# A change to a kernel

A Trainium2 kernel in raw Bass. Each change is traced through the code before it is run; then its result is given, and at the end why.

## The inputs

The reference program's inputs, by name, type and shape:

~~~text
x: float32 [8, 128, 256]
ctx_2048: float32 [8, 128, 256]
mask_BxS2_bk0: bool [8, 128]
L0_attn_W_attn: float32 [256, 768]
L0_attn_W_proj: float32 [256, 256]
L0_attn_lambda_q1: float32 [256]
L0_attn_lambda_k1: float32 [256]
L0_attn_lambda_q2: float32 [256]
L0_attn_lambda_k2: float32 [256]
L0_xattn_W_fc: float32 [256, 256]
L0_xattn_b_fc: float32 [256]
L0_xattn_W_q: float32 [256, 256]
L0_xattn_b_q: float32 [256]
L0_xattn_W_k: float32 [256, 256]
L0_xattn_b_k: float32 [256]
L0_xattn_W_v: float32 [256, 256, 1, 1]
L0_xattn_b_v: float32 [256]
L0_ffn_ln1_w: float32 [256]
L0_ffn_ln2_w: float32 [256]
L0_ffn_kv_d_w: float32 [256, 64]
L0_ffn_q_d_w: float32 [256, 64]
L0_ffn_k_u_w: float32 [64, 128]
L0_ffn_v_u_w: float32 [64, 256]
L0_ffn_q_u_w: float32 [64, 128]
L0_ffn_rope_k_w: float32 [256, 128]
L0_ffn_rope_q_w: float32 [64, 128]
L0_ffn_o_w: float32 [256, 256]
L0_ffn_sh_gate: float32 [256, 128]
L0_ffn_sh_up: float32 [256, 128]
L0_ffn_sh_down: float32 [128, 256]
L0_ffn_r_gate: float32 [7, 256, 128]
L0_ffn_r_up: float32 [7, 256, 128]
L0_ffn_r_down: float32 [7, 128, 256]
L0_ffn_router_w: float32 [256, 7]
L0_ffn_router_b: float32 [7]
L1_attn_Wq: float32 [256, 256]
L1_attn_Wk: float32 [256, 256]
L1_attn_Wv: float32 [256, 256]
L1_attn_Wo: float32 [256, 256]
L1_attn_gamma: float32 [16]
L1_attn_beta: float32 [16]
L1_ffn_router_w: float32 [64, 256]
L1_ffn_gate_up_proj: float32 [64, 128, 256]
L1_ffn_down_proj: float32 [64, 256, 64]
L1_ffn_shared_gate_w: float32 [64, 256]
L1_ffn_shared_up_w: float32 [64, 256]
L1_ffn_shared_down_w: float32 [256, 64]
L1_ffn_shared_expert_gate_w: float32 [1, 256]
~~~

## The kernel

This version passes the check below. Parts that the changes do not touch are left out, as marked.

~~~python
from contextlib import ExitStack
import numpy as np
import concourse.bass as bass
from concourse import mybir
F32 = mybir.dt.float32
BF16 = mybir.dt.bfloat16
F32R = mybir.dt.float32r
I32 = mybir.dt.int32
U8 = mybir.dt.uint8
ALU = mybir.AluOpType
ACT = mybir.ActivationFunctionType
AX_X = mybir.AxisListType.X
P = 128
NB = 8
D = 256
KC = D // P
# ... lines 17 to 22 left out
E0, E1 = 8, 65
# ... lines 24 to 28 left out
WEIGHTS = {
# ... lines 30 to 32 left out
    "w_rt0": KC * E0,
    "w1_qk": KC * 512, "w1_v": KC * D, "w1_o": KC * D, "w_rt1": KC * E1,
    "cols": 16,
}
ROWS = {"lam": 4 * D, "bv": D, "rb": E0, "gb": 2 * HD}
# ... lines 38 to 44 left out
def build(nc, t_in, out):
    Phase.total = {}
    common = {"xcur": 1, "xt_ps": 1, "xt_sb": 1}
    attn = dict(common, qk_ps=1, v_ps=1, va_sb=1, mv_sb=2, s_ps=2, o_ps=1, rec=1, o_sb=1,
                z_sb=1)
# ... lines 50 to 56 left out
    ROUTE0 = Phase("route0", dict(common, ht_m=1, ht_h=1, ht=1, lg_ps=1, lg_sb=1))
    RULE0 = Phase("rule0", dict(lg_e=1, r1=1, r2=1, r3=8, r4=1, r5=1, r6=1, cb=1, cbt_ps=2, cbt_sb=2), turns=1)
    MOE0 = Phase("moe0", dict(z_sb=8, bst=8, bag=8, bve=2, bpw=2, x_out=8), turns=1)
    ATTN1 = Phase("attn1", dict(attn, **norm, fm_g=1, fm_b=1, fm_s=1, fm_c=1, fm_q=1, fm_v=1, fm_e=1, fm_p=1, fm_r=1, fm_y=1, yt_ps=1,
                                k_a=1, qk_a=1, sub=2, exp=2, ze=1, **proj))
    XATTN1 = Phase("xattn1", dict(common, s_ps=1, mxr=1, mx=1, exp=1, pt_ps=1, pt_a=1, pr_ps=1, rec=1, rv=1,
                                  z_sb=1, bst=1, bag=1, bve=1, bpw=1, x_out=1))
    ROUTE1 = Phase("route1", dict(common, ht_m=1, ht_h=1, ht=1, lg_ps=1, lg_sb=1))
    RULE1 = Phase("rule1", dict(lg_e=1, r1=8, r2=1, r3=1, r4=1, r5=1, r6=1, r7=1, cb=1, cbt_ps=2, cbt_sb=2), turns=1)
    MOE1 = Phase("moe1", dict(z_sb=8, bst=8, bag=8, bve=2, bpw=2, x_out=8), turns=1)
    ctx = ExitStack()
    with ctx:
        def sb(name, shape, dt=F32):
            return ctx.enter_context(nc.sbuf_tensor(name, shape, dt))
        def sem(name):
            return ctx.enter_context(nc.semaphore(name))
# ... lines 73 to 80 left out
        R = {n: sb("row_" + n, [P, c]) for n, c in ROWS.items()}
# ... lines 82 to 95 left out
        xT = sb("xT", [P, KC, P])
# ... lines 97 to 127 left out
        lg0, lg1 = sb("lg0", [P, NB, E0]), sb("lg1", [P, NB, E1])
# ... lines 129 to 133 left out
        ex = sb("ex", [P, NB, E1])
        es = sb("es", [P, NB, 64])
        rsm = sb("rsm", [P, 4, NB])
        cbs0, cbs1 = sb("cbs0", [P, NB, E0]), sb("cbs1", [P, NB, E1])
        cbT = sb("cbT", [E1, NB, P])
# ... lines 139 to 149 left out
        S = ctx.enter_context(nc.psum_tensor("S", [P, 2048], F32))
        T = [ctx.enter_context(nc.psum_tensor(f"T{k}", [P, 512], F32)) for k in range(2)]
        M = ctx.enter_context(nc.psum_tensor("M", [P, 512], F32))
        OB = ctx.enter_context(nc.psum_tensor("OB", [P, 512], F32))
# ... lines 154 to 158 left out
        sems = {n: sem("s_" + n) for n in names}
        s_x0, s_x1, s_ctxt, s_ctx, s_cst, s_row = sem("s_x0"), sem("s_x1"), sem("s_ctxt"), sem("s_ctx"), sem("s_cst"), sem("s_row")
        s_w = {n: sem("s_w_" + n) for n in ("a", "b", "c", "d", "e")}
        s_mk, s_mk2 = sem("s_mk"), sem("s_mk2")
        s_init, s_pinit, s_lam, s_lame = sem("s_init"), sem("s_pinit"), sem("s_lam"), sem("s_lame")
        s_cbd, s_out = [sem("s_cbd0"), sem("s_cbd1")], sem("s_out")
        s_blk = [sem("s_blk0"), sem("s_blk1")]
        s_wb = [sem("s_wb0"), sem("s_wb1")]
        s_bm, s_bh, s_bl = sem("s_bm"), sem("s_bh"), sem("s_bl")
        s_hm, s_hh, s_hl = sem("s_hm"), sem("s_hh"), sem("s_hl")
        s_gu, s_sil, s_h0, s_hid, s_dn = sem("s_gu"), sem("s_sil"), sem("s_h0"), sem("s_hid"), sem("s_dn")
        WGROUP = {"w0_qk": "a", "w0_v": "a", "w0_o": "a", "wx_fc": "b", "wx_q": "b", "wx_k": "b", "wx_v": "b",
                  "cols": "b", "wm_lat": "c", "wm_kx": "c", "wm_kr": "c", "wm_up": "c", "wm_qr": "c", "wm_o": "c",
                  "w_rt0": "d", "w1_qk": "e", "w1_v": "e", "w1_o": "e", "w_rt1": "e"}
        NW = {g: 16 * sum(1 for v in WGROUP.values() if v == g) for g in "abcde"}
        def wait(eng, ph, s, i, k=0, past=False):
            per = ph.fires.get(s, 0)
            if per == 0 and (k or not (isinstance(i, int) or past)):
                return
            if per == 0:
                i = 0
            v = ph.base.get(s, 0) + per * i + k
            if isinstance(v, int) and v <= 0:
                return
            eng.wait_ge(sems[s], v)
        s_apart = {"dve": sem("s_apart_dve"), "pool": sem("s_apart_pool"), "act": sem("s_apart_act")}
        def apart(eng, who):
# ... lines 186 to 191 stand in the diff
            return W["cols"][:, c:c + 1]
        XT_SCALE = {"mla0": 0, "route0": 2}
        QB, KB, FB = 4, 6, 8
        D0 = nc.dram_tensor("route0_w", (E0, NB * P), F32, kind="Internal").ap()
        D1 = nc.dram_tensor("route1_w", (E1, NB * P), F32, kind="Internal").ap()
        block = ctx.enter_context(nc.Block())
        MOES = {
            "moe0": dict(ph=MOE0, prev=ROUTE0, rule=RULE0, w=t_in["blocks0"], dram=D0, cols=E0, n=8, scale=0.125, u0=0, dmas=1),
            "moe1": dict(ph=MOE1, prev=ROUTE1, rule=RULE1, w=t_in["blocks1"], dram=D1, cols=E1, n=33, scale=1.0, u0=16, dmas=2),
        }
        BEFORE = {"moe0": 0, "moe1": MOES["moe0"]["n"] // 2 * MOES["moe0"]["dmas"]}
        def spread_in(name, k):
            m = MOES[name]
            return (BEFORE[name] + m["dmas"] * k) * 16 if isinstance(k, int) else k * (16 * m["dmas"]) + 16 * BEFORE[name]
        def landed(name, k):
            k0 = MOES[name]["u0"] // 4
            return (k0 + k) * 16 if isinstance(k, int) else k * 16 + 16 * k0
        @block.sync
        def _(sp):
            sp.dma_start(CONST[:, :], t_in["consts"]).then_inc(s_cst, 16)
            sp.dma_start(X[:, 0:2, :], t_in["x"].rearrange("b t d -> t b d")[:, 0:2, :]).then_inc(s_x0, 16)
            def weights(g):
                for n, gg in WGROUP.items():
                    if gg == g:
                        sp.dma_start(W[n][:, :], t_in[n]).then_inc(s_w[g], 16)
            weights("a")
            for n in ROWS:
                sp.dma_start(R[n][:, :], t_in["row_" + n].to_broadcast([P, ROWS[n]])).then_inc(s_row, 16)
# ... lines 220 to 228 left out
            def moe(name, which):
                m = MOES[name]
                dr, u0, n_blocks = m["dram"], m["u0"], m["n"]
                def load_w(n, slot):
                    src = m["w"][n] if isinstance(n, int) else m["w"][bass.ds(n, 1), :, :]
                    sp.dma_start(blk[slot][:, :], src).then_inc(s_blk[slot], 16)
                def load_b(n, slot):
                    def spread(e, p0, np_):
                        row = dr[e:e + 1, :] if isinstance(e, int) else dr[bass.ds(e, 1), :]
                        sp.dma_start(wb[slot][p0:p0 + np_, :], row.to_broadcast([np_, NB * P])).then_inc(s_wb[slot], 16)
                    first = isinstance(n, int) and n == 0
                    if which == 0:
                        spread(E0 - 1 if first else n - 1, 0, P)
                    else:
                        spread(E1 - 1 if first else n * 2 - 2, 0, 64)
                        spread(E1 - 1 if first else n * 2 - 1, 64, 64)
# ... lines 245 to 289 left out
        def walk(turn, eng, rule=None, experts=None, last=None):
            for name, chain in (("moe0", [ATTN0, XATTN0, MLA0, ROUTE0]), ("moe1", [ATTN1, XATTN1, ROUTE1])):
# ... lines 292 to 307 left out
        def _(pool):
# ... lines 309 to 314 left out
            pool.memset(cbs0[:, :, E0 - 1:E0], 1.0).then_inc(s_pinit, 1)
# ... lines 316 to 322 left out
            def a0(ph, i):
                if "rms_p" in ph.fires:
                    power(ph, i, "rms_e", "rms_p", rms[:, 2:3], rms[:, 1:2])
            def a1(ph, i, old):
                if ph in (ROUTE0, ROUTE1):
                    wait(pool, ph, "ht_m", i, 1)
                    wait(pool, ph, "xt_sb", i, 1)
                    dst = HTl[:, :, i, :] if isinstance(i, int) else HTl[:, :, bass.ds(i, 1), :]
                    apart(pool, "pool")
                    pool.tensor_tensor(dst, xT[:, :, :], xm[:, :, :], ALU.subtract).then_inc(sems["ht"], 1)
                    return
                if ph in (ATTN1, XATTN1):
# ... lines 335 to 337 left out
                if old and ph in (ATTN0, XATTN0):
                    d2(*old)
                masked(ph, i, 1)
            def e(ph, i):
                if ph is XATTN0:
                    if isinstance(i, int) and i == 0:
# ... lines 344 to 347 left out
                    pool.tensor_tensor(at(X, i), at(X, i), R["bv"][:, :], ALU.add).then_inc(sems["xbv"], 1)
            def d2(ph, i):
                if "bve" in ph.fires:
                    power(ph, i, "bve", "bpw", rstd[:, :], bve[:, :])
                if ph is MLA0:
                    power(ph, i, "hms", "hpw", hrm[:, 2:3], hrm[:, 1:2])
                    wait(pool, ph, "hpw", i, 1)
                    apart(pool, "pool")
                    pool.tensor_tensor(at(H, i), z[:, :], hrm[:, 2:3].to_broadcast([P, D]), ALU.mult).then_inc(sems["hn"], 1)
# ... lines 357 to 368 left out
            def experts(m, name):
                b0 = m["u0"] // 2
                def split(n, slot, k):
                    pool.wait_ge(s_bm, n + (b0 + 1))
                    if not isinstance(n, int) or n + b0 >= 2:
# ... lines 374 to 381 left out
            def turn(now, before, after, old):
                if old and not (now and now[0] in (ATTN0, XATTN0)):
                    d2(*old)
# ... lines 385 to 387 left out
                if after:
                    a0(*after)
# ... lines 390 to 392 left out
        def _(act):
# ... lines 394 to 396 left out
            def wait_src(ph, i):
                before = {"xattn0": ATTN0, "mla0": XATTN0, "attn1": MOE0, "xattn1": ATTN1, "route1": XATTN1}
                if ph is ATTN0:
                    act.wait_ge(s_x0, 16)
                    if not isinstance(i, int) or i >= 2:
                        act.wait_ge(s_x1, 16)
                if ph.name in before:
                    if ph is ATTN1:
                        act.wait_ge(sems["x_out"], MOE0.base["x_out"] + 1 + i)
                    else:
                        wait(act, before[ph.name], "x_out", i, 1)
                if ph is ROUTE0:
                    wait(act, MLA0, "hn", i, 1)
            def tokens(ph, i):
                wait_src(ph, i)
                wait(act, ph, "xt_ps", i)
                if "rms_e" in ph.fires:
                    wait(act, ph, "rms_e", i)
                    apart(act, "act")
                    act.activation(junk_a[:, :], at(X, i), ACT.Square,
                                   accum_out=rms[:, 0:1]).then_inc(sems["xc0"], 1)
                else:
                    apart(act, "act")
                    act.activation(xcur[:, :], at(H if ph is ROUTE0 else X, i), ACT.Copy).then_inc(sems["xcur"], 1)
            def scaled(ph, i):
                if "rms_e" in ph.fires:
                    wait(act, ph, "rms_p", i, 1)
                    apart(act, "act")
                    act.activation(xcur[:, :], at(X, i), ACT.Copy,
                                   scale=rms[:, 2:3]).then_inc(sems["xcur"], 1)
            def a0(ph, i):
# ... lines 428 to 433 stand in the diff
                        wait(act, ph, "ht", i)
                    wait(act, ph, "ht_m", i)
                    for k in range(KC):
                        c_ = XT_SCALE[ph.name] + k
                        ins = act.activation(xT[:, k, :], src[:, k, :], ACT.Copy, scale=col(c_))
                    ins.then_inc(sems["xt_sb"], 1)
                else:
                    wait(act, ph, "ht", i)
                    wait(act, ph, "ht_m", i)
                    act.activation(xT[:, :, :], src, ACT.Copy).then_inc(sems["xt_sb"], 1)
            def a1(ph, i):
                first = isinstance(i, int) and i == 0
                if first:
                    act.wait_ge(s_pinit, N_INIT)
                t0 = T[0][:, :].rearrange("p (k t) -> p k t", t=P)
                t1 = T[1][:, :].rearrange("p (k t) -> p k t", t=P)
                if ph in (ROUTE0, ROUTE1):
                    return
                if ph is XATTN1:
                    return
                if ph is ATTN1:
                    return
                if ph in (ATTN0, XATTN0):
                    wait(act, ph, "qk_ps", i, 1)
                    wait(act, ph, "mv_sb", i)
                    wait(act, ph, "s_ps", i)
                    if ph is ATTN0:
                        if first:
# ... lines 462 to 475 left out
            def e(ph, i):
# ... lines 477 to 482 left out
                if ph is MLA0:
                    wait(act, ph, "lat_ps", i, 1)
                    wait(act, ph, "v_ps", i)
                    act.activation(latT[:, :], M[:, 256:256 + P], ACT.Copy).then_inc(sems["lat_sb"], 1)
# ... lines 487 to 490 left out
            def values(ph, i):
                if ph in (ROUTE0, ROUTE1):
                    wait(act, ph, "ht_m", i, 1)
                    dst = HTh[:, :, i, :] if isinstance(i, int) else HTh[:, :, bass.ds(i, 1), :]
# ... lines 495 to 500 left out
                dst = VA[:, i, :, 0:HD] if isinstance(i, int) else VA[:, bass.ds(i, 1), :, 0:HD]
                act.activation(dst, M[:, 256:512].rearrange("p (h d) -> p h d", h=NH), ACT.Copy).then_inc(sems["va_sb"], 1)
# ... lines 503 to 512 left out
            def b(ph, i, h):
                if ph in (ROUTE0, ROUTE1) or ph is XATTN1 and h:
                    return
                if ph is XATTN1:
# ... lines 517 to 533 left out
            def c(ph, i, part):
                if ph in (ROUTE0, ROUTE1):
                    return
                if ph is XATTN1:
# ... lines 538 to 547 left out
            def d1(ph, i):
                if "ot_ps" in ph.fires:
                    wait(act, ph, "ot_ps", i, 1)
                    act.activation(OT[:, :, :], M[:, 0:D], ACT.Copy).then_inc(sems["ot_sb"], 1)
            def rule(ph):
                if ph is RULE0:
                    n = E0
                    wait(act, ROUTE0, "lg_sb", NB)
                    act.activation(ex[:, :, 0:E0], lg0[:, :, :], ACT.Exp, scale=-1.0).then_inc(sems["lg_e"], 1)
                else:
                    n = E1
                    wait(act, ph, "r3", 0, 1)
                    act.activation(ex[:, :, 0:64], sel[:, :, :], ACT.Exp)
                    act.activation(ex[:, :, 64:65], lg1[:, :, 64:65], ACT.Exp, scale=-1.0).then_inc(sems["lg_e"], 1)
                for h, bank in enumerate((OB, T[0])):
# ... lines 563 to 565 left out
            def experts(m, name):
                u0, b0 = m["u0"], m["u0"] // 2
                def split(n, slot, k):
                    act.wait_ge(s_bm, n + (b0 + 1))
                    if not isinstance(n, int) or n + b0 >= 2:
                        act.wait_ge(s_dn, n * 2 + (2 * b0 - 2))
                    act.activation(blkh[slot][:, :], blkm[:, :], ACT.Copy).then_inc(s_bh, 1)
                def high(half, u):
                    act.wait_ge(s_hm, u + 1)
                    if not isinstance(u, int) or u >= 2:
                        act.wait_ge(s_dn, u - 1)
                    act.activation(hidh[half][:, :], hidm[half][:, :], ACT.Copy).then_inc(s_hh, 1)
                def unit(half, u, slot, k):
                    act.wait_ge(s_gu, u + 1)
                    if not isinstance(u, int) or u >= 2:
# ... lines 581 to 584 left out
            def turn(now, before, after, old):
# ... lines 586 to 590 left out
                if before:
                    c(*before, 0)
                    b(*before, 1)
# ... lines 594 to 597 left out
                if before:
                    c(*before, 1)
                if after:
                    scaled(*after)
                    a0(*after)
# ... lines 603 to 610 left out
                if before:
                    d1(*before)
            walk(turn, act, rule, experts)
        @block.vector
        def _(dve):
# ... lines 616 to 619 left out
            lr = R["lam"][:, :].rearrange("p (a n) -> p a n", a=4)
            for j in range(2):
                if j:
                    dve.wait_ge(s_lam, 1)
                dve.tensor_tensor_reduce(out=junk[:, :], in0=lr[:, 2 * j, :], in1=lr[:, 2 * j + 1, :], scale=1.0,
                                         scalar=0.0, op0=ALU.mult, op1=ALU.add,
# ... lines 626 to 630 left out
            dve.tensor_scalar(lam[:, 5:6], lam[:, 4:5], 0.2, -c8, ALU.add, ALU.mult).then_inc(s_init, 1)
            dve.wait_ge(s_init, 3)
            dve.scalar_tensor_tensor(qscale[:, :], in0=CONST[:, C_SEL + 1:C_SEL + 2], scalar=lam[:, 5:6],
                                     in1=CONST[:, C_SEL:C_SEL + 1], op0=ALU.mult, op1=ALU.add).then_inc(s_lam, 1)
            def a0(ph, i):
                if "rms_e" in ph.fires:
                    wait(dve, ph, "xc0", i, 1)
                    wait(dve, ph, "rms_p", i)
                    dve.tensor_scalar(rms[:, 1:2], rms[:, 0:1], 1.0 / D, EPS, ALU.mult, ALU.add).then_inc(sems["rms_e"], 1)
            def reference_features(ph, i):
                if ph is XATTN0:
                    wait(dve, ph, "rn_ps", i, 1)
                    wait(dve, ph, "xbv", i, 1)
                    dve.tensor_tensor(at(X, i), M[:, 0:D], at(X, i), ALU.add).then_inc(sems["x_ref"], 1)
            def a1(ph, i):
                if ph is MLA0:
                    for s, tb, cc, dst in ((1, T[1], C_SIN, rope2), (0, T[0], C_COS, rope1)):
                        wait(dve, ph, "qk_ps" if s == 0 else "rot_ps", i, 1)
                        dve.tensor_tensor(dst[:, :, :], tb[:, :].rearrange("p (k t) -> p k t", t=P),
                                          CONST[:, cc:cc + P].unsqueeze(1).to_broadcast([P, 2 * KC, P]),
                                          ALU.mult).then_inc(sems["rope_a" if s == 0 else "rope_b"], 1)
                    wait(dve, ph, "rope_a", i, 1)
                    wait(dve, ph, "rope_b", i, 1)
                    wait(dve, ph, "mv_sb", i)
                    wait(dve, ph, "s_ps", i)
                    dve.tensor_tensor(raw[:, :, :], rope1[:, KC:2 * KC, :], rope2[:, KC:2 * KC, :],
                                      ALU.add).then_inc(sems["k_sb"], 1)
                    for r_, rows in enumerate(HALVES):
                        ins = dve.tensor_tensor(stat[rows, :, r_, :], rope1[rows, 0:KC, :], rope2[rows, 0:KC, :], ALU.add)
                    ins.then_inc(sems["q_sb"], 1)
                if ph in (ROUTE0, ROUTE1):
                    wait(dve, ph, "xt_sb", i, 1)
                    wait(dve, ph, "ht_h", i)
                    wait(dve, ph, "ht", i)
                    dve.tensor_scalar(xm[:, :, :].bitcast(I32), xT[:, :, :].bitcast(I32), HIGH, None,
# ... lines 666 to 674 stand in the diff
                src = T[0][:, :].rearrange("p (h d) -> p h d", d=HD)
                def g(c_):
                    return R["gb"][:, c_ * HD:c_ * HD + HD].unsqueeze(1).to_broadcast([P, 2 * NH, HD])
                def per_head(k):
                    return fms[:, k, :].unsqueeze(2).to_broadcast([P, 2 * NH, HD])
                if part == 0:
                    wait(dve, ph, "qk_ps", i, 1)
                    wait(dve, ph, "fm_q", i)
                    wait(dve, ph, "yt_ps", i)
                    dve.tensor_tensor(fm1[:, :, :], src, g(0), ALU.mult).then_inc(sems["fm_g"], 1)
                    wait(dve, ph, "fm_g", i, 1)
                    dve.tensor_tensor(fm2[:, :, :], fm1[:, :, :], g(1), ALU.add).then_inc(sems["fm_b"], 1)
                    wait(dve, ph, "fm_b", i, 1)
                    dve.tensor_reduce(fms[:, 0, :], fm2[:, :, :], AX_X, ALU.add).then_inc(sems["fm_s"], 1)
                    wait(dve, ph, "fm_s", i, 1)
                    dve.scalar_tensor_tensor(fm1[:, :, :], in0=per_head(0), scalar=-1.0 / HD, in1=fm2[:, :, :],
                                             op0=ALU.mult, op1=ALU.add).then_inc(sems["fm_c"], 1)
                if part == 1:
                    wait(dve, ph, "fm_q", i, 1)
                    dve.tensor_reduce(fms[:, 1, :], fm2[:, :, :], AX_X, ALU.add).then_inc(sems["fm_v"], 1)
                    wait(dve, ph, "fm_v", i, 1)
                    dve.tensor_scalar(fms[:, 2, :], fms[:, 1, :], 1.0 / HD, EPS, ALU.mult, ALU.add).then_inc(sems["fm_e"], 1)
                if part == 2:
                    wait(dve, ph, "fm_p", i, 1)
                    dve.reciprocal(fms[:, 0, :], fms[:, 3, :]).then_inc(sems["fm_r"], 1)
# ... lines 700 to 706 left out
            def rule0(ph):
                dve.wait_ge(s_pinit, N_INIT)
                wait(dve, ph, "lg_e", 0, 1)
                dve.tensor_scalar(es[:, :, 0:7], ex[:, :, 0:7], 1.0, None, ALU.add).then_inc(sems["r1"], 1)
# ... lines 711 to 717 left out
                dve.tensor_tensor(rsm[:, 0, :], m8[:, :, 0], m8[:, :, 1], ALU.add).then_inc(sems["r4"], 1)
# ... lines 719 to 723 left out
                dve.tensor_tensor(sel[:, :, 0:E0], p16[:, :, 0:E0], rep0[:, :, 0:E0], ALU.subtract).then_inc(sems["r6"], 1)
                wait(dve, ph, "r6", 0, 1)
                dve.tensor_tensor(cbs0[:, :, 0:E0 - 1], sel[:, :, 0:E0 - 1],
                                  rsm[:, 1, :].unsqueeze(2).to_broadcast([P, NB, E0 - 1]), ALU.mult).then_inc(sems["cb"], 1)
            def rule1(ph):
                wait(dve, ROUTE1, "lg_sb", NB)
                for i in range(NB):
                    dve.max(m8[:, i, :], lg1[:, i, 0:64]).then_inc(sems["r1"], 1)
                wait(dve, ph, "r1", 0, NB)
                for i in range(NB):
                    ins = dve.match_replace(rep1[:, i, :], m8[:, i, :], lg1[:, i, 0:64], -3e38)
                ins.then_inc(sems["r2"], 1)
                dve.tensor_tensor(sel[:, :, :], lg1[:, :, 0:64], m8[:, :, 0:1].to_broadcast([P, NB, 64]),
# ... lines 737 to 739 left out
                dve.tensor_tensor(sel[:, :, :], lg1[:, :, 0:64], rep1[:, :, :], ALU.not_equal).then_inc(sems["r4"], 1)
                dve.tensor_scalar(rsm[:, 2, :], ex[:, :, 64], 1.0, None, ALU.add)
# ... lines 742 to 745 left out
                dve.tensor_reduce(rsm[:, 0, :], es[:, :, :], AX_X, ALU.add).then_inc(sems["r6"], 1)
# ... lines 747 to 751 left out
            def b(ph, i, h, after):
                if ph in (ROUTE0, ROUTE1):
                    return
                if ph is XATTN1:
                    if h:
                        return
                    if isinstance(i, int) and i == 0:
# ... lines 759 to 780 left out
            def c(ph, i, part):
                if ph in (ROUTE0, ROUTE1):
                    return
                if ph is XATTN1:
# ... lines 785 to 787 left out
                    wait(dve, ph, "z_sb", i)
                    dve.reciprocal(recm[:, 1:2], recm[:, 0:1]).then_inc(sems["rec"], 1)
                    wait(dve, ph, "rec", i, 1)
                    v = VALID[:, i:i + 1] if isinstance(i, int) else VALID[:, bass.ds(i, 1)]
                    dve.tensor_tensor(recm[:, 2:3], recm[:, 1:2], v, ALU.mult).then_inc(sems["rv"], 1)
                    return
                if part == 0:
                    if ph is not ATTN1:
                        wait(dve, ph, "pt_ps", i, 2)
                        dve.tensor_copy(PT[:, 4:8, :], T[0][:, :]).then_inc(sems["pt_d"], 1)
                    return
                ob = OB[:, 0:NH * (HD + 1)].rearrange("p (h d) -> p h d", h=NH)
                wait(dve, ph, "o_ps", i, 1)
                den = ob[:, :, HD:HD + 1]
                if ph is ATTN1:
                    dve.tensor_scalar(mx[:, :], den, EPS, None, ALU.add).then_inc(sems["ze"], 1)
                    wait(dve, ph, "ze", i, 1)
                    den = mx[:, :]
                dve.reciprocal(rec[:, :], den).then_inc(sems["rec"], 1)
                wait(dve, ph, "rec", i, 1)
                wait(dve, ph, "z_sb", i)
                dve.tensor_tensor(O[:, :].rearrange("p (h d) -> p h d", h=NH), ob[:, :, 0:HD],
                                  rec[:, :].unsqueeze(2).to_broadcast([P, NH, HD]), ALU.mult).then_inc(sems["o_sb"], 1)
            def layernorm(ph, i):
                wait(dve, ph, "z_sb", i, 1)
                dve.bn_stats(bst[:, :], z[:, :]).then_inc(sems["bst"], 1)
                wait(dve, ph, "bst", i, 1)
                apart(dve, "dve")
# ... lines 816 to 824 stand in the diff
                if ph in (ROUTE0, ROUTE1):
                    return
                wait(dve, ph, "x_out", i)
                if ph is XATTN0:
                    wait(dve, ph, "o_sb", i, 1)
                    dve.tensor_tensor(z[:, :], O[:, :], at(X, i), ALU.add).then_inc(sems["z_sb"], 1)
                elif ph is XATTN1:
                    wait(dve, ph, "pr_ps", i, 1)
                    wait(dve, ph, "rv", i, 1)
                    dve.scalar_tensor_tensor(z[:, :], in0=OB[:, 0:D], scalar=recm[:, 2:3], in1=at(X, i),
                                             op0=ALU.mult, op1=ALU.add).then_inc(sems["z_sb"], 1)
                elif ph is ATTN0:
                    wait(dve, ph, "pr_ps", i, 1)
                    dve.scalar_tensor_tensor(z[:, :], in0=OB[:, 0:D], scalar=OUT0, in1=at(X, i),
                                             op0=ALU.mult, op1=ALU.add).then_inc(sems["z_sb"], 1)
                elif ph is MLA0:
                    wait(dve, ph, "pr_ps", i, 1)
                    wait(dve, ph, "hn", i)
                    dve.tensor_tensor(z[:, :], OB[:, 0:D], at(X, i), ALU.add).then_inc(sems["z_sb"], 1)
                    wait(dve, ph, "z_sb", i, 1)
                    dve.tensor_tensor(at(X, i), z[:, :], at(X, i), ALU.add).then_inc(sems["xh"], 1)
                    dve.tensor_tensor_reduce(out=junk[:, :], in0=z[:, :], in1=z[:, :], scale=1.0, scalar=0.0,
                                             op0=ALU.mult, op1=ALU.add, accum_out=hrm[:, 0:1]).then_inc(sems["hsq"], 1)
                    wait(dve, ph, "hsq", i, 1)
                    dve.tensor_scalar(hrm[:, 1:2], hrm[:, 0:1], 1.0 / D, EPS, ALU.mult, ALU.add).then_inc(sems["hms"], 1)
                    return
                else:
                    wait(dve, ph, "pr_ps", i, 1)
                    dve.tensor_tensor(z[:, :], OB[:, 0:D], at(X, i), ALU.add).then_inc(sems["z_sb"], 1)
                layernorm(ph, i)
            def experts(m, name):
                u0, b0 = m["u0"], m["u0"] // 2
                ub = [M, OB]
                def split(n, slot, k):
                    dve.wait_ge(s_blk[slot], landed(name, k))
                    if not isinstance(n, int) or n + b0 >= 1:
# ... lines 861 to 864 left out
                def unit(half, u, slot, k):
                    later = not isinstance(u, int) or u >= 2
# ... lines 867 to 888 left out
                if name == "moe0":
# ... lines 890 to 893 left out
                    dve.tensor_scalar(MKN[:, :, :], MK[:, :, :], -NEG, NEG, ALU.mult, ALU.add).then_inc(s_mk2, 1)
            def last(ph):
                m = MOES[ph.name]
                for h in range(2):
                    dve.wait_ge(s_dn, m["u0"] + 2 * m["n"] - 1 + h)
                    for i in range(4 * h, 4 * h + 4):
                        dve.tensor_tensor(Z[:, i, :], S[:, i * D:i * D + D], X[:, i, :], ALU.add).then_inc(sems["z_sb"], 1)
                    wait(dve, ph, "z_sb", 0, 4 * h + 4)
                    for i in range(4 * h, 4 * h + 4):
                        dve.bn_stats(bst8[:, i, :], Z[:, i, :]).then_inc(sems["bst"], 1)
                    wait(dve, ph, "bst", 0, 4 * h + 4)
                    for i in range(4 * h, 4 * h + 4):
                        dve.bn_aggr(bag8[:, i, :], bst8[:, i, :]).then_inc(sems["bag"], 1)
                    wait(dve, ph, "bag", 0, 4 * h + 4)
                    dve.tensor_scalar(bve8[:, 4 * h:4 * h + 4], bag8[:, 4 * h:4 * h + 4, 1], EPS, None, ALU.add).then_inc(sems["bve"], 1)
                for h in range(2):
                    wait(dve, ph, "bpw", 0, h + 1)
                    for i in range(4 * h, 4 * h + 4):
                        dve.tensor_scalar(X[:, i, :], Z[:, i, :], bag8[:, i, 0:1], rstd8[:, i:i + 1],
                                          ALU.subtract, ALU.mult).then_inc(sems["x_out"], 1)
            def turn(now, before, after, old):
                if now:
                    a1(*now)
                if before:
                    c(*before, 0)
                if after:
                    a0(*after)
                if after:
# ... lines 922 to 929 stand in the diff
                    feature_map(*after, 1)
                if before and before[0] is not ATTN1:
                    c(*before, 1)
                if after:
# ... lines 934 to 942 stand in the diff
        def _(pe):
            pe.wait_ge(s_cst, 16)
            def mm(out_, lhsT, rhs, start=True, stop=True, **kw):
                return pe.matmul(out_, lhsT, rhs, start=start, stop=stop, **kw)
            def over_k(out_, lhsT, rhs):
                for k in range(KC):
                    ins = mm(out_, lhsT(k), rhs(k), start=(k == 0), stop=(k == KC - 1))
                return ins
# ... lines 951 to 957 stand in the diff
                ins.then_inc(sems["xt_ps"], 1)
            def a1(ph, i):
                first = isinstance(i, int) and i == 0
                t0 = T[0][:, :].rearrange("p (k t) -> p k t", t=P)
                t1 = T[1][:, :].rearrange("p (k t) -> p k t", t=P)
                if ph is ATTN1:
                    return
                wait(pe, ph, "xt_sb", i, 1)
                if ph in (ROUTE0, ROUTE1):
                    n = E0 if ph is ROUTE0 else E1
# ... lines 968 to 974 stand in the diff
                    wait(pe, ph, "exp", i)
                    if first:
                        wait(pe, ph, "sub", i)
                        pe.wait_ge(s_mk2, 1)
                    mk = MKN[:, i, :] if isinstance(i, int) else MKN[:, bass.ds(i, 1), :]
                    mm(S[:, 0:P], identb[:, :], mk, stop=False)
                    for k in range(KC):
                        ins = mm(S[:, 0:P], xT[:, k, :], cx[:, k], start=False, stop=(k == KC - 1))
                    ins.then_inc(sems["s_ps"], 1)
                    return
                if ph is ATTN0:
                    if first:
                        pe.wait_ge(s_w["a"], NW["a"])
                    w, v = wv("w0_qk"), wv("w0_v")
                    for c in range(4):
                        ins = over_k(t0[:, c, :], lambda k: w[:, k, c * P:c * P + P], lambda k: xT[:, k, :])
                    ins.then_inc(sems["qk_ps"], 1)
                if ph is XATTN0:
                    wait(pe, ph, "rf_sb", i, 1)
                    for k in range(KC):
                        ins = pe.transpose(M[:, k * P:k * P + P], rT[:, k, :], ident)
                    ins.then_inc(sems["rn_ps"], 1)
                    for n, wn in enumerate(("wx_q", "wx_k")):
                        w = wv(wn)
                        for c in range(KC):
                            ins = over_k(t0[:, KC * n + c, :], lambda k: w[:, k, c * P:c * P + P], lambda k: rT[:, KC * n + k, :])
# ... lines 1001 to 1003 left out
                if ph is MLA0:
                    kx, kr, up = wv("wm_kx"), wv("wm_kr"), wv("wm_up", 3)
                    for c in range(KC):
                        over_k(t1[:, KC + c, :], lambda k: kr[:, k, c * P:c * P + P], lambda k: xT[:, k, :])
# ... lines 1008 to 1011 left out
                    for c in range(KC):
                        cs = slice(c * P, c * P + P)
                        for k in range(KC):
                            mm(t0[:, KC + c, :], kx[:, k, cs], xT[:, k, :], start=(k == 0), stop=False)
# ... lines 1016 to 1018 left out
                    mm(M[:, 256:512], latT[:, :], up[:, 2, :]).then_inc(sems["v_ps"], 1)
                    return
                src = rT[:, KC:2 * KC, :] if ph is XATTN0 else xT[:, :, :]
                over_k(M[:, 256:512], lambda k: src[:, k, :], lambda k: v[:, k, :]).then_inc(sems["v_ps"], 1)
            def e(ph, i):
                first = isinstance(i, int) and i == 0
                if ph is XATTN0:
                    if first:
# ... lines 1027 to 1029 left out
                    cx = CTXT[:, :, i, :] if isinstance(i, int) else CTXT[:, :, bass.ds(i, 1), :]
                    for c in range(KC):
                        over_k(t1[:, KC + c, :], lambda k: w[:, k, c * P:c * P + P], lambda k: cx[:, k])
                    wait(pe, ph, "xt_sb", i, 1)
                    for c in range(KC):
                        ins = over_k(t1[:, c, :], lambda k: w[:, k, c * P:c * P + P], lambda k: xT[:, k, :])
                    ins.then_inc(sems["rf_ps"], 1)
                if ph is MLA0:
                    if first:
# ... lines 1039 to 1041 left out
                    over_k(M[:, 256:256 + P], lambda k: lt[:, k, :], lambda k: xT[:, k, :]).then_inc(sems["lat_ps"], 1)
                if ph is ATTN1:
                    if first:
# ... lines 1045 to 1048 left out
                    over_k(T[0][:, :], lambda k: xT[:, k, :], lambda k: w[:, k, :]).then_inc(sems["qk_ps"], 1)
                    over_k(M[:, 256:512], lambda k: xT[:, k, :], lambda k: v[:, k, :]).then_inc(sems["v_ps"], 1)
# ... lines 1051 to 1057 left out
            def b(ph, i, js):
                if ph in (ROUTE0, ROUTE1, XATTN1):
                    return
                wait(pe, ph, "mv_sb", i, js[0] // 2 + 1)
                if ph is MLA0:
                    wait(pe, ph, "q_sb", i, 1)
                    if isinstance(i, int) and i == 0:
# ... lines 1065 to 1068 left out
                if ph is ATTN1 and isinstance(i, int):
                    wait(pe, MOE0, "z_sb", 1)
# ... lines 1071 to 1078 left out
            def c(ph, i, now, part):
                if ph in (ROUTE0, ROUTE1):
                    return
                if ph is XATTN1:
# ... lines 1083 to 1086 left out
                    cx = CTX[:, i, :] if isinstance(i, int) else CTX[:, bass.ds(i, 1), :]
                    if isinstance(i, int):
                        pe.wait_ge(s_ctx, 16)
                    wait(pe, ph, "pt_a", i, 1)
                    wait(pe, ph, "z_sb", i)
                    mm(OB[:, 0:D], PT[:, 0, :], cx).then_inc(sems["pr_ps"], 1)
                    return
                def pv(q):
                    if q == 0:
                        wait(pe, ph, "z_sb", i)
# ... lines 1097 to 1101 left out
                    for h in range(4 * q, 4 * q + 4):
                        vv = VA[:, i, h, :] if isinstance(i, int) else VA[:, bass.ds(i, 1), h, :]
                        ins = mm(OB[:, 17 * h:17 * h + 17], PT[:, h, :], vv)
# ... lines 1105 to 1121 left out
                elif part == 0:
# ... lines 1123 to 1126 left out
                elif part == 1:
# ... lines 1128 to 1140 left out
            def d1(ph, i, after):
# ... lines 1142 to 1151 left out
                for k in range(KC):
                    ins = pe.transpose(M[:, k * P:k * P + P], O[:, k * P:k * P + P], ident)
                ins.then_inc(sems["ot_ps"], 1)
            def d2(ph, i):
                if "ot_ps" not in ph.fires:
                    return
                w = wv({"attn0": "w0_o", "mla0": "wm_o", "attn1": "w1_o"}[ph.name])
                wait(pe, ph, "ot_sb", i, 1)
                over_k(OB[:, 0:D], lambda k: OT[:, k, :], lambda k: w[:, k, :]).then_inc(sems["pr_ps"], 1)
            def rule(ph):
                cbs = cbs0 if ph is RULE0 else cbs1
                wait(pe, ph, "cb", 0, 1)
                wait(pe, ph, "z_sb", 0, past=True)
                for i in range(NB):
                    bank = (OB, T[0])[i // 4]
# ... lines 1167 to 1169 left out
            def experts(m, name):
                u0, n_blocks, prev = m["u0"], m["n"], m["prev"]
                ub = [M, OB]
                wait(pe, prev, "ht", NB)
                wait(pe, prev, "ht_h", NB)
                wait(pe, prev, "lg_sb", NB)
                wait(pe, m["rule"], "cbt_sb", 0, 2)
                wait(pe, m["ph"], "z_sb", 0)
# ... lines 1178 to 1183 left out
                def gate_up(half, u, slot, n):
# ... lines 1185 to 1187 left out
                    if not isinstance(u, int) or u >= 2:
# ... lines 1189 to 1200 left out
                    for t in range(4):
                        tok = 4 * half + t
                        ins = parts3(S[:, D * tok:D * tok + D], [h_[half][:, t * P:t * P + P] for h_ in (hidh, hidl)],
                                     [b[slot][:, 512:768] for b in (blkh, blkl)],
                                     start=False, stop=False, skip_group_check=True)
                    ins.then_inc(s_dn, 1)
                for j in range(4):
                    mm(S[:, 512 * j:512 * j + 512], identb[:, :], zerob[:, :], stop=False, skip_group_check=True)
                gate_up(0, u0, 0, 0)
                gate_up(1, u0 + 1, 0, 0)
                down(0, u0, 0)
                with pe.Fori(0, (n_blocks - 1) // 2) as j:
                    for k in range(4):
                        slot, half = 1 - k // 2, k % 2
                        u = j * 4 + (u0 + 2 + k)
                        gate_up(half, u, slot, j * 2 + (1 + k // 2))
                        down(1 - half, j * 4 + (u0 + 1 + k), (0, 1, 1, 0)[k])
                if n_blocks % 2 == 0:
                    u = u0 + 2 * (n_blocks - 1)
                    gate_up(0, u, 1, n_blocks - 1)
                    down(1, u - 1, 0)
                    gate_up(1, u + 1, 1, n_blocks - 1)
                    down(0, u, 1)
                    down(1, u + 1, 1)
                else:
# ... lines 1226 to 1231 stand in the diff
                if early:
                    a0(*after)
                if before:
                    c(*before, now, 0)
                if early:
                    e(*after)
                elif now:
                    b(*now, (0,))
                if before:
                    c(*before, now, 1)
                if early:
                    if now:
                        b(*now, (0, 1))
                    if before:
                        d1(*before, after)
                    if now:
                        b(*now, (2, 3))
                else:
                    if now:
# ... lines 1251 to 1257 stand in the diff
                    if now:
                        b(*now, (2,))
                    if after and after[0] is MLA0:
                        e(*after)
                    if now:
                        b(*now, (3,))
                if before:
                    if not early:
                        d1(*before, after)
                    d2(*before)
            walk(turn, pe, rule, experts)
def constants():
    c = np.zeros((P, C_END), np.float32)
    p, t = np.arange(P)[:, None], np.arange(P)[None, :]
    c[:, C_ID:C_ID + P] = p == t
    c[:, C_TRI:C_TRI + P] = p <= t
    c[:, C_NEG:C_NEG + P] = np.where(t > p, np.float32(NEG), np.float32(0))
    inv = np.float32(1) / np.power(np.float32(10000), np.arange(0, RD, 2, dtype=np.float32) / np.float32(RD))
    ang = np.outer(np.arange(P, dtype=np.float32), inv.astype(np.float32)).astype(np.float32)
    emb = np.concatenate([ang, ang], axis=-1).T
    for row in range(P):
        d = row % HD
        if d < RD:
            c[row, C_COS:C_COS + P] = 1
        else:
# ... lines 1283 to 1287 left out
def kernel(**inputs):
# ... lines 1289 to 1319 left out
    rt0 = np.zeros((D, E0), np.float32)
    rt0[:, :7] = a["L0_ffn_router_w"]
    rb = np.zeros((E0,), np.float32)
    rb[:7] = a["L0_ffn_router_b"]
# ... lines 1324 to 1336 left out
    arrays = {
# ... lines 1338 to 1340 left out
        "row_bv": row(a["L0_xattn_b_v"]), "row_rb": row(rb), "row_gb": row(a["L1_attn_gamma"], a["L1_attn_beta"]),
# ... lines 1342 to 1361 left out
~~~

## The check

Each version is built for the chip and then run in the instruction-level simulator with its race detector on. The run must end, and the outputs must be finite and agree with the reference within bounds. A version can fail by a data race, a semaphore race, a deadlock, NaN or inf, wrong values, a read of memory that it has not written, or a refusal by the build. The simulator fills memory that was never written with NaN and refuses most reads of bytes that still belong to an earlier tile.

## Change 1, to the kernel above

~~~diff
--- before.py
+++ after.py
@@ -186,6 +186,8 @@
             eng.sem_inc(s_apart[who], 1)
         def at(buf, i):
             return buf[:, i, :] if isinstance(i, int) else buf[:, bass.ds(i, 1), :]
+        def logits(i):
+            return M[:, 256:512] if isinstance(i, int) and i == 0 else OB
         def wv(n, k=KC):
             return W[n][:, :].rearrange("p (k n) -> p k n", k=k)
         def col(c):
@@ -428,6 +430,7 @@
                 if isinstance(i, int) and ph is XATTN0:
                     act.wait_ge(s_w["b"], NW["b"])
                 wait(act, ph, "xt_ps", i, 1)
+                wait(act, ph, "lg_ps", i)
                 src = M[:, 0:D].rearrange("p (k t) -> p k t", k=KC)
                 if ph.name in XT_SCALE:
                     if ph is ROUTE0:
@@ -666,9 +669,9 @@
                                       ALU.bitwise_and).then_inc(sems["ht_m"], 1)
                     wait(dve, ph, "lg_ps", i, 1)
                     if ph is ROUTE0:
-                        dve.tensor_tensor(at(lg0, i), M[:, 256:256 + E0], R["rb"][:, :], ALU.add).then_inc(sems["lg_sb"], 1)
+                        dve.tensor_tensor(at(lg0, i), logits(i)[:, 0:E0], R["rb"][:, :], ALU.add).then_inc(sems["lg_sb"], 1)
                     else:
-                        dve.tensor_copy(at(lg1, i), M[:, 256:256 + E1]).then_inc(sems["lg_sb"], 1)
+                        dve.tensor_copy(at(lg1, i), logits(i)[:, 0:E1]).then_inc(sems["lg_sb"], 1)
             def feature_map(ph, i, part):
                 if ph is not ATTN1:
                     return
@@ -816,9 +819,6 @@
                 dve.bn_aggr(bag[:, :], bst[:, :]).then_inc(sems["bag"], 1)
                 wait(dve, ph, "bag", i, 1)
                 dve.tensor_scalar(bve[:, :], bag[:, 1:2], EPS, None, ALU.add).then_inc(sems["bve"], 1)
-                if ph is not XATTN1:
-                    normed(ph, i)
-            def normed(ph, i):
                 wait(dve, ph, "bpw", i, 1)
                 dve.tensor_scalar(at(X, i), z[:, :], bag[:, 0:1], rstd[:, 0:1], ALU.subtract, ALU.mult).then_inc(sems["x_out"], 1)
             def d2(ph, i):
@@ -922,8 +922,6 @@
                     feature_map(*after, 0)
                 if before and before[0] is ATTN1:
                     c(*before, 1)
-                if before and before[0] is XATTN1:
-                    d2(*before)
                 if now:
                     b(*now, 0, after)
                 if after:
@@ -934,9 +932,7 @@
                     feature_map(*after, 2)
                 if now:
                     b(*now, 1, after)
-                if before and before[0] is XATTN1:
-                    normed(*before)
-                elif before:
+                if before:
                     d2(*before)
             walk(turn, dve, rule, experts, last)
         @block.tensor
@@ -951,7 +947,8 @@
             def a0(ph, i):
                 wait(pe, ph, "xcur", i, 1)
                 wait(pe, ph, "va_sb", i)
-                wait(pe, ph, "lg_sb", i)
+                if isinstance(i, int) and i < 2:
+                    wait(pe, ph, "lg_sb", i)
                 wait(pe, ph, "xt_sb", i)
                 for k in range(KC):
                     ins = pe.transpose(M[:, k * P:k * P + P], xcur[:, k * P:k * P + P], ident)
@@ -968,7 +965,10 @@
                     w = wv("w_rt0" if ph is ROUTE0 else "w_rt1")
                     if first:
                         pe.wait_ge(s_w["d" if ph is ROUTE0 else "e"], NW["d" if ph is ROUTE0 else "e"])
-                    over_k(M[:, 256:256 + n], lambda k: xT[:, k, :], lambda k: w[:, k, :]).then_inc(sems["lg_ps"], 1)
+                    if not first:
+                        wait(pe, ph, "lg_sb", i)
+                        wait(pe, ph, "z_sb", i, past=True)
+                    over_k(logits(i)[:, 0:n], lambda k: xT[:, k, :], lambda k: w[:, k, :]).then_inc(sems["lg_ps"], 1)
                     return
                 if ph is XATTN1:
                     cx = CTXT[:, :, i, :] if isinstance(i, int) else CTXT[:, :, bass.ds(i, 1), :]
@@ -1226,6 +1226,9 @@
                     down(1, u0 + 2 * n_blocks - 1, 0)
             def turn(now, before, after, old):
                 early = after and after[0] is ATTN1
+                router = after and now and now[0] in (ROUTE0, ROUTE1) and not (isinstance(now[1], int) and now[1] == 0)
+                if router:
+                    a0(*after)
                 if now:
                     a1(*now)
                     y(*now)
@@ -1251,7 +1254,7 @@
                         b(*now, (1,))
                     if before and before[0] is not ATTN1:
                         c(*before, now, 2)
-                    if after:
+                    if after and not router:
                         a0(*after)
                     if after and after[0] is XATTN0:
                         e(*after)
~~~

### Trace

1. Hunks, in order.
 - `logits(i)`: `M[:, 256:512]` for a static 0, otherwise the tensor `OB`.
 - ACT `a0`: adds `wait(act, ph, "lg_ps", i)`.
 - DVE `a1`: logits are read through `logits(i)`, 8 or 65 columns.
 - DVE `layernorm`: `normed` is folded back in for every phase.
 - DVE `turn`: the early `d2` and the separate `normed` for XATTN1 go; one `d2(*before)` stands at the end.
 - PE `a0`: the `lg_sb` wait is kept only for static i < 2.
 - PE `a1`: for tokens other than static 0, waits on `lg_sb` and `z_sb`; the matmul goes to `logits(i)`.
 - PE `turn`: `a0(*after)` is hoisted above `a1(*now)` when now is a router token other than static 0.

2. Operands. `logits(0)[:, 0:n]` slices an AP of M and is columns 256 to 256+n, as before. `OB[:, 0:n]` is at most 65 fp32, within one 2 KiB bank. PE writes PSUM and DVE reads it with one PSUM input, the other being `R["rb"]` in SBUF. All engines get i from the same `walk`; its body is partly left out. `first` in PE is the same test as in `logits`, so the M/OB choice agrees with the waits under `if not first`.

3. xT: may ACT overwrite it while PE still reads it? For now=3, after=4 the PE queue is a0(4), a1(3). So `xt_ps` for token 4 no longer says that the logits matmul of token 3 is done. ACT a0(4) writes `xT`. Its new wait takes `lg_ps` to base+4, which is tokens 0 to 3 finished, the increment sitting on the matmul itself. Token 1: base+1, token 0's matmul. Token 7: base+7. For token 0 the value is only the base, already reached. The other readers of xT are covered: DVE by `ht_m` i and Pool by `ht` i. This hazard closes at that wait.

4. The M bank: can the hoisted transposes meet another engine there? The Trainium skill's PSUM page says two engines on one bank and quadrant collide even at disjoint columns. DVE reads M only for token 0's logits. a0(1) is not hoisted, since now is static 0, and it waits `lg_sb` to base+1. If token 1 were a register index the wait would be dropped; `act.wait_ge(s_x0, 16)` with its `i >= 2` companion suggests tokens 0 and 1 are static, but the walk lines are left out. a0(2) stands later in the same PE queue and needs no more. ACT reads M in a0(i); PE a0(i+1) waits `xt_sb` to base+i+1, after that read. So token 2's transposes wait for tokens 0 and 1 to be copied.

5. Is there another ACT reader of M at the phase edge? In the turn now=ROUTE0 0, before=MLA0 7, d1 transposes O into M and ACT copies it to OT. The next turn's a0(2) is now first on PE. PE `d2(MLA0, 7)` ran before it and held the queue at `wait(pe, ph, "ot_sb", i, 1)`, so the OT read is finished. The waits in d1's left-out lines are not changed. For ROUTE1 the earlier phase is XATTN1, which fires no `ot_ps`.

6. The OB bank: who used it last? For now=ROUTE0 1, MLA0 token 7 has its DVE read in `z[:, :], OB[:, 0:D]`, counted by `z_sb`. `wait(pe, ph, "z_sb", i, past=True)` has per = 0; k is 0 and past is set, so it does not return, i becomes 0, and v is the base: every earlier phase's firing. That holds for a register i too. The same covers XATTN1's eight reads before ROUTE1. MLA0's earlier OB read, `o_sb`, comes before its own projection. Token 0 uses M precisely while OB is still occupied by token 7 of the phase before.
 Between router tokens: a1(3) waits `lg_sb` to base+3, so DVE has read tokens 1 and 2 out of OB before it is rewritten. DVE waits `lg_ps` i+1 before reading. `start` on k=0 clears OB's bits; no other group is open there in these turns.

7. After the last router token, `rule` transposes into OB. It waits `cb`. For RULE0, `cb` follows `lg_e`, which ACT fires after `wait(act, ROUTE0, "lg_sb", NB)`; RULE1 begins with `wait(dve, ROUTE1, "lg_sb", NB)`. All OB logits have been read by then. The experts start with `wait(pe, prev, "lg_sb", NB)`.

8. Deadlock in the router pipeline? Turn now=3 on PE: a0(4) needs xcur for token 4 and `xt_sb` base+4, token 3's copy. ACT a0(3) needs xt_ps token 3 and `lg_ps` base+3, token 2's matmul, which PE issued in the turn now=2, before this point. That matmul needed `xt_sb` of token 2 and `lg_sb` of tokens 0 and 1, both from earlier turns. a1(3) needs the same `xt_sb` base+4 as a0(4), so putting a0 first adds no cycle. xcur(4) on ACT waits `xt_ps` base+4, tokens 0 to 3 transposed, also earlier. Last: now=7 has no after in that chain, `router` is falsy, and `if after and not router` is skipped.

9. The new ACT wait in phases without `lg_ps`: a register i returns; a static one waits the base, 0 (skipped) before ROUTE0 and 8 in ATTN1 or XATTN1, long reached. The increments come from PE alone.

10. DVE with `d2` last. `d2(XATTN1)` waits `pr_ps` and `rv`. `rv` comes from c on DVE; the old early d2 ran ahead of `c(*before, 1)`, so it must already be fired by `c(*before, 0)`, still ahead. `layernorm` then waits `bpw`, from Pool `d2(*old)` at the start of Pool's next turn. Does Pool's current turn need something DVE emits after d2? Nothing in DVE's turn follows d2 now, and the earlier `normed` was last as well. For now=ROUTE1 0, Pool a1 needs `ht_m` and `xt_sb`, both before d2.

11. Does PE starve? PE c for XATTN1 token i waits `z_sb` base+i, token i-1's z, written at the end of the preceding DVE turn. DVE b(now) needs scores, which PE a1 issues ahead of c. ACT tokens for ROUTE1 0 need x_out of XATTN1 0, many turns old. `bst`, `bag`, `bve` and `bpw` keep their waits in one chain, and the last write to X follows `bpw`. Lines 759 to 780, DVE's b, are left out, but b cannot need a later d2 in any printed line.

12. Weighing: no printed line leaves a new access unordered. The riskiest are ACT's rewrite of xT, closed by `wait(act, ph, "lg_ps", i)`, and PE's first write of OB, closed by the `z_sb` wait with `past=True`. The remaining doubt is the left-out walk and d1 lines. The forecast is a pass.

Verdict before the run: it passes the check (chance of passing: 89 in 100).

### Result

The version passed the check.

## Why change 1 passed

A near version failed with a data race:

~~~text
RaceCondition: Single-core race (core 0)
WRITE(xT) without proper synchronization with prior op READ(xT) which is PE instruction #1393, but this WRITE is only synchronized with PE instructions through #1392.
Prior Instruction I-4736 :  PE Matmult wait:S[s_z_sb]>=24 out=[dt.float32@OB_set:[[512, 128], [1, 8]]] in=[dt.float32@w_rt0_set:[[16, 128], [1, 8]], dt.float32@xT_set:[[256, 128], [1, 128]]] start_tensor_calc=True stop_tensor_calc=False tile_size=(128, 128) tile_position=(0, 0) 
[cut]
~~~

From that version to this one:

~~~diff
--- before.py
+++ after.py
@@ -431,4 +431,5 @@
                     act.wait_ge(s_w["b"], NW["b"])
                 wait(act, ph, "xt_ps", i, 1)
+                wait(act, ph, "lg_ps", i)
                 src = M[:, 0:D].rearrange("p (k t) -> p k t", k=KC)
                 if ph.name in XT_SCALE:
~~~

The most fragile place is `xT`. The hoisted `a0(*after)` puts the next token's transposes ahead of the current token's logits matmuls on the PE queue. Before the change the order was the reverse, and the TensorE page says matmuls start and complete in program order, so `xt_ps` for token i also covered the logits matmuls of token i-1. That protection is gone.

The near version shows the loss. Its prior reader is a PE Matmult from `w_rt0` and `xT` into `OB`, waiting `S[s_z_sb]>=24`. Three earlier phases of 8 firings give 24, so it is a ROUTE0 logits matmul, and `start_tensor_calc=True` makes it the k = 0 half. The write is synchronized with PE through #1392 only, while the read is #1393. The printed part of the message does not name the writer. The only printed writer of `xT` is ACT's copy in `a0`, scaled in ROUTE0, and in the near version its `xt_ps` wait was released by the last hoisted transpose.

The only line that differs is `wait(act, ph, "lg_ps", i)`. In a router phase it waits for base+i, the logits matmuls of tokens 0 to i-1. That increment rides on the k = 1 matmul, which completes after k = 0. The deciding rule comes from the message: a write must be ordered after the earlier read, not merely after the instruction before that read.

On the chip: not run.

The trace in hindsight. The forecast was right. Step 3 decided it: it saw that `xt_ps` no longer covers the logits matmul and closed the hazard with the `lg_ps` wait, the very line the near version lacks. Step 6's reading of the `past=True` wait agrees with the printed `S[s_z_sb]>=24`. Steps 4, 8 and 11 leaned in part on the left-out walk or on DVE's left-out b, and step 5 on the left-out waits in d1. The pass settles those doubts for the simulator only.

To carry over. When a PE queue is reordered so that transposes for the next token precede the current token's matmuls, check each writer of the matmul's input buffer for a wait on the matmul's own semaphore, since the transpose semaphore no longer implies that read is done.
